# A change to a kernel

A Trainium2 kernel in Tile for eight cores. Each change is traced through the code before it is run; then its result is given, and at the end why.

## The reference

~~~python
import numpy as np
import jax
import jax.numpy as jnp
def _softmax(x, axis=-1):
    return jax.nn.softmax(x, axis=axis)
def _gelu(x):
    return jax.nn.gelu(x, approximate=True)
def _silu(x):
    return jax.nn.silu(x)
def _sigmoid(x):
    return jax.nn.sigmoid(x)
def _layernorm(x, axis=-1, eps=1e-05):
    m = jnp.mean(x, axis=axis, keepdims=True)
    v = jnp.var(x, axis=axis, keepdims=True)
    return (x - m) / jnp.sqrt(v + eps)
def _scatter_add(tgt, idx, src, axis=0):
    return tgt.at[idx].add(src)
def _segment_sum(src, seg, n):
    return jax.ops.segment_sum(src, seg, n)
kernel_name = 'mk_macaron_d1_jaxref_r8_6863ba'
def setup_float32(seed: int=0):
    np.random.seed(seed)
    _w = jnp.asarray
    def _L0_attn_setup():
        import jax, jax.numpy as jnp
        import numpy as np
        D_MODEL, H, DK, DV = (128, 16, 64, 64)
        key = jax.random.key(0)
        ks = jax.random.split(key, 9)
        s = lambda fan_in: 1.0 / np.sqrt(fan_in)
        return {'x': jax.random.normal(ks[0], (2, 256, D_MODEL), dtype=jnp.float32), 'Wq': jax.random.uniform(ks[1], (D_MODEL, H * DK), jnp.float32, -s(D_MODEL), s(D_MODEL)), 'bq': jax.random.uniform(ks[2], (H * DK,), jnp.float32, -s(D_MODEL), s(D_MODEL)), 'Wk': jax.random.uniform(ks[3], (D_MODEL, DK), jnp.float32, -s(D_MODEL), s(D_MODEL)), 'bk': jax.random.uniform(ks[4], (DK,), jnp.float32, -s(D_MODEL), s(D_MODEL)), 'Wv': jax.random.uniform(ks[5], (D_MODEL, DV), jnp.float32, -s(D_MODEL), s(D_MODEL)), 'bv': jax.random.uniform(ks[6], (DV,), jnp.float32, -s(D_MODEL), s(D_MODEL)), 'Wo': jax.random.uniform(ks[7], (H * DV, D_MODEL), jnp.float32, -s(H * DV), s(H * DV)), 'bo': jax.random.uniform(ks[8], (D_MODEL,), jnp.float32, -s(H * DV), s(H * DV))}
    _L0_attn_in = _L0_attn_setup()
    def _L0_ffn_setup():
        import jax, jax.numpy as jnp
        import numpy as np
        K = 2
        key = jax.random.key(0)
        ks = jax.random.split(key, 9)
        B, S, D, O, E = (4, 128, 128, 128, 8)
        sc = 0.02
        return {'x': jax.random.normal(ks[0], (B, S, D), dtype=jnp.float32), 'gate_w': jax.random.normal(ks[1], (D, E), dtype=jnp.float32) * sc, 'gate_b': jax.random.normal(ks[2], (E,), dtype=jnp.float32) * sc, 'w1': jax.random.normal(ks[3], (E, D, O), dtype=jnp.float32) * sc, 'b1': jax.random.normal(ks[4], (E, O), dtype=jnp.float32) * sc, 'w2': jax.random.normal(ks[5], (E, O, O), dtype=jnp.float32) * sc, 'b2': jax.random.normal(ks[6], (E, O), dtype=jnp.float32) * sc, 'w3': jax.random.normal(ks[7], (E, O, O), dtype=jnp.float32) * sc, 'b3': jax.random.normal(ks[8], (E, O), dtype=jnp.float32) * sc}
    _L0_ffn_in = _L0_ffn_setup()
    _d = {'L0_attn_x': _L0_attn_in['x'], 'L0_attn_Wq': _L0_attn_in['Wq'], 'L0_attn_bq': _L0_attn_in['bq'], 'L0_attn_Wk': _L0_attn_in['Wk'], 'L0_attn_bk': _L0_attn_in['bk'], 'L0_attn_Wv': _L0_attn_in['Wv'], 'L0_attn_bv': _L0_attn_in['bv'], 'L0_attn_Wo': _L0_attn_in['Wo'], 'L0_attn_bo': _L0_attn_in['bo'], 'L0_ffn_gate_w': _L0_ffn_in['gate_w'], 'L0_ffn_gate_b': _L0_ffn_in['gate_b'], 'L0_ffn_w1': _L0_ffn_in['w1'], 'L0_ffn_b1': _L0_ffn_in['b1'], 'L0_ffn_w2': _L0_ffn_in['w2'], 'L0_ffn_b2': _L0_ffn_in['b2'], 'L0_ffn_w3': _L0_ffn_in['w3'], 'L0_ffn_b3': _L0_ffn_in['b3']}
    _x0 = _d['L0_attn_x']
    _d['L0_attn_x'] = jax.random.normal(jax.random.fold_in(jax.random.key(0), 1), (8, 512, 128), dtype=_x0.dtype)
    del _x0
    return _d
def reference_float32(L0_attn_x, L0_attn_Wq, L0_attn_bq, L0_attn_Wk, L0_attn_bk, L0_attn_Wv, L0_attn_bv, L0_attn_Wo, L0_attn_bo, L0_ffn_gate_w, L0_ffn_gate_b, L0_ffn_w1, L0_ffn_b1, L0_ffn_w2, L0_ffn_b2, L0_ffn_w3, L0_ffn_b3):
    def _L0_attn_ref(x, Wq, bq, Wk, bk, Wv, bv, Wo, bo):
        import jax, jax.numpy as jnp
        import numpy as np
        D_MODEL, H, DK, DV = (128, 16, 64, 64)
        B, S, _ = x.shape
        q = (x @ Wq + bq).reshape(B, S, H, DK)
        k = x @ Wk + bk
        v = x @ Wv + bv
        scores = jnp.einsum('bshd,btd->bhst', q, k) / np.sqrt(DK).astype(x.dtype)
        w = jax.nn.softmax(scores, axis=-1)
        out = jnp.einsum('bhst,btd->bshd', w, v).reshape(B, S, H * DV)
        return out @ Wo + bo
    def _L0_ffn_ref(x, gate_w, gate_b, w1, b1, w2, b2, w3, b3):
        import jax, jax.numpy as jnp
        import numpy as np
        K = 2
        E = gate_w.shape[-1]
        logits = jnp.einsum('bsd,de->bse', x, gate_w) + gate_b
        probs = jax.nn.softmax(logits, axis=1)
        vals, idx = jax.lax.top_k(probs, K)
        h = jax.nn.relu(jnp.einsum('bsd,edo->ebso', x, w1) + b1[:, None, None, :])
        h = jax.nn.relu(jnp.einsum('ebso,eop->ebsp', h, w2) + b2[:, None, None, :])
        y = jax.nn.relu(jnp.einsum('ebso,eop->ebsp', h, w3) + b3[:, None, None, :])
        onehot = jax.nn.one_hot(idx, E, dtype=x.dtype)
        w_tok = jnp.einsum('bske,bsk->bse', onehot, vals)
        ind = onehot.max(axis=2)
        v = jnp.einsum('ebso,bse->eo', y, w_tok)
        out = jnp.einsum('bse,eo->bso', ind, v)
        return out
    x = L0_attn_x
    x = x + 0.5 * _L0_ffn_ref(_layernorm(x, axis=-1), L0_ffn_gate_w, L0_ffn_gate_b, L0_ffn_w1, L0_ffn_b1, L0_ffn_w2, L0_ffn_b2, L0_ffn_w3, L0_ffn_b3)
    x = x + _L0_attn_ref(_layernorm(x, axis=-1), L0_attn_Wq, L0_attn_bq, L0_attn_Wk, L0_attn_bk, L0_attn_Wv, L0_attn_bv, L0_attn_Wo, L0_attn_bo)
    x = x + 0.5 * _L0_ffn_ref(_layernorm(x, axis=-1), L0_ffn_gate_w, L0_ffn_gate_b, L0_ffn_w1, L0_ffn_b1, L0_ffn_w2, L0_ffn_b2, L0_ffn_w3, L0_ffn_b3)
    return x
_drawn_inputs = setup_float32
def setup_float32(seed=0):
    import zlib
    import numpy as np
    out = dict(_drawn_inputs(seed))
    spreads = {}
    factors = {'L0_attn_Wq': 4.941,
     'L0_attn_bq': 8.0,
     'L0_attn_Wk': 5.005,
     'L0_attn_bk': 64.0,
     'L0_attn_Wv': 2.986,
     'L0_attn_bo': 9.178,
     'L0_ffn_gate_b': 64.0,
     'L0_ffn_w1': 8.0,
     'L0_ffn_b1': 8.0,
     'L0_ffn_w2': 8.0,
     'L0_ffn_b2': 8.0,
     'L0_ffn_w3': 4.378,
     'L0_attn_bv': 4.343}
    for name, (base, spread) in spreads.items():
        noise = np.random.default_rng([zlib.crc32(name.encode()), seed]).standard_normal(out[name].shape)
        drawn = base * np.exp(spread * noise) if base else spread * noise
        out[name] = jnp.asarray(drawn.astype(out[name].dtype))
    for name, factor in factors.items():
        out[name] = (out[name] * factor).astype(out[name].dtype)
    return out
def setup_inputs():
    return {k: jnp.asarray(v).astype(jnp.bfloat16) for k, v in setup_float32(0).items()}
def reference(**inputs):
    out = reference_float32(**{k: v.astype(jnp.float32) for k, v in inputs.items()})
    return jax.tree.map(lambda v: v.astype(jnp.bfloat16), out)
~~~

## The kernel

This version passes the check below. Lines that stand in the diff are not repeated here, as marked.

~~~python
from concourse import mybir
ACT = mybir.ActivationFunctionType
ALU = mybir.AluOpType
AX = mybir.AxisListType
ENG = mybir.EngineType
F32 = mybir.dt.float32
BF = mybir.dt.bfloat16
F16 = mybir.dt.float16
ALL = [list(range(8))]
def input_shard_spec():
    return {"L0_attn_x": (("core_a", "core_b", "hbm"), None, None)}
def kernel(tc, ins, outs):
    nc = tc.nc
# ... lines 14 to 223 stand in the diff
                for u in range(4):
                    pr = g * 4 + u
                    nc.tensor.matmul(qp[:, u, :], wq[:, pr * 128:(pr + 1) * 128], xaT[:, j * 128:(j + 1) * 128], start=True, stop=True)
                qT = rot.tile([128, 4, 128], F16, name="qT")
                nc.vector.tensor_tensor(qT[:], qp[:], biasT[:, 16 + g * 4:20 + g * 4].unsqueeze(2).to_broadcast([128, 4, 128]), ALU.add)
                qTs[i] = qT
            def scores(i, c):
                if c == 0:
                    wts[i] = rot.tile([128, 4, 2, 4, 128], BF, name="wt_att")
                sc = psc.tile([128, 2, 512], F32, name="sc")
                for ab in range(2):
# ... lines 235 to 247 stand in the diff
                av = avs[i, ab]
                rc = rot.tile([128, 4], F32, name="rc")
                nc.vector.reciprocal(rc[:], av[:, :, 64])
                nc.vector.tensor_tensor(ons[i][:, :, ab, :], av[:, :, 0:64], rc[:].unsqueeze(2).to_broadcast([128, 4, 64]), ALU.mult)
            def otr(i):
                ot = pm.tile([128, 4, 128], F16, name="m")
                for u in range(4):
                    nc.tensor.transpose(ot[:, u, :], ons[i][:, u].rearrange("p a d -> p (a d)"), id16[:])
                oT = rot.tile([128, 4, 128], F16, name="oT")
                nc.vector.tensor_copy(oT[:], ot[:])
# ... lines 258 to 335 stand in the diff
~~~

## The check

Each version is built for the chip and then run in the instruction-level simulator with its race detector on. The run must end, and the outputs must be finite and agree with the reference within bounds. A version can fail by a data race, a semaphore race, a deadlock, NaN or inf, wrong values, a read of memory that it has not written, or a refusal by the build. The simulator fills memory that was never written with NaN and refuses most reads of bytes that still belong to an earlier tile. Tile gives a tile its slot at its first write; tiles of one tag take their slots in the order in which the code first writes them, while other ready work may be reordered; a deadlock over slots is found when the kernel is built. The race detector takes semaphore waits and drains, with what follows from them, as order. Queue order serves between TensorE's matmuls and transposes, except in the row-tile case below; on another engine it does not order a compute instruction's write after an earlier compute instruction's read, whatever the distance. It also counts as data races, when nothing orders them, two engines on one PSUM bank and 32-partition quadrant, reads included; two matmuls from different row tiles of one tiling mode into one bank and quadrant; and two Pool instructions in which different Q7 cores both read or both write the same 16 partitions, the cores being counted from each operand's start partition. A wait on an engine's compute instruction covers its earlier compute instructions. Most reads of SBUF or PSUM bytes last written under another tensor's name are refused, padding included.

## Change 1, to the kernel above

~~~diff
--- before.py
+++ after.py
@@ -14,210 +14,265 @@
     out = outs[0]
     I = ins
     with tc.sbuf_pool(name="const", bufs=1) as cst, tc.sbuf_pool(name="work", bufs=1) as wk, tc.sbuf_pool(name="rot", bufs=2) as rot:
+        ve = {n: cst.tile([128, 128], BF, name=f"ve{n}") for n in "ac"}
+        xall = cst.tile([128, 8, 512], BF, name="xall")
+        iall = cst.tile([128, 8, 512], BF, name="iall")
         nc.scalar.preload_act_table_set("natural_log_exp_and_others")
-        x = cst.tile([128, 4, 128], BF, name="x")
-        nc.sync.dma_start(x[:], I["L0_attn_x"].rearrange("b (p j) d -> p (b j) d", j=4))
-        rows = cst.tile([32, 128], BF, name="rows")
-        nc.gpsimd.dma_start(rows[0:8, :], I["L0_ffn_b1"][:, :])
-        nc.gpsimd.dma_start(rows[8:16, :], I["L0_ffn_b2"][:, :])
-        nc.gpsimd.dma_start(rows[16:24, :], I["L0_attn_bq"].rearrange("(r c) -> r c", c=128))
-        w1 = cst.tile([128, 8, 128], BF, name="w1")
-        w2 = cst.tile([128, 8, 128], BF, name="w2")
-        w3 = cst.tile([128, 8, 128], BF, name="w3")
-        gw = cst.tile([128, 8], BF, name="gw")
-        nc.sync.dma_start(w1[:], I["L0_ffn_w1"].rearrange("e d o -> d e o"))
-        nc.sync.dma_start(gw[:], I["L0_ffn_gate_w"][:, :])
-        nc.sync.dma_start(w2[:], I["L0_ffn_w2"].rearrange("e d o -> d e o"))
-        nc.sync.dma_start(w3[:], I["L0_ffn_w3"].rearrange("e d o -> d e o"))
-        nb3 = cst.tile([128, 8, 128], BF, name="nb3")
-        nc.gpsimd.dma_start(nb3[:].rearrange("p e o -> p (e o)"), I["L0_ffn_b3"].rearrange("(a e) o -> a (e o)", a=1).to_broadcast([128, 1024]))
-        b3r = cst.tile([8, 128], BF, name="b3r")
-        nc.gpsimd.dma_start(b3r[:], I["L0_ffn_b3"][:, :])
-        bv = cst.tile([1, 64], BF, name="bv")
-        nc.gpsimd.dma_start(bv[:], I["L0_attn_bv"].rearrange("(a e) -> a e", a=1))
-        bo = cst.tile([1, 128], BF, name="bo")
-        nc.gpsimd.dma_start(bo[:], I["L0_attn_bo"].rearrange("(a e) -> a e", a=1))
-        wk2 = cst.tile([128, 2, 64], BF, name="wk2")
-        nc.sync.dma_start(wk2[:, 0, :], I["L0_attn_Wk"][:, :])
-        wv = cst.tile([128, 64], BF, name="wv")
-        nc.sync.dma_start(wv[:], I["L0_attn_Wv"][:, :])
-        wq = cst.tile([128, 1024], BF, name="wq")
-        nc.sync.dma_start(wq[:], I["L0_attn_Wq"][:, :])
-        wo = cst.tile([128, 8, 128], BF, name="wo")
-        nc.sync.dma_start(wo[:], I["L0_attn_Wo"].rearrange("(c p) o -> p c o", p=128))
-        warm = cst.tile([128, 512], BF, name="warm")
-        nc.vector.memset(warm[:], 0.0)
-        id32 = cst.tile([128, 128], F32, name="id32")
-        nc.gpsimd.memset(id32[:], 1.0)
-        nc.gpsimd.affine_select(out=id32[:], in_=id32[:], compare_op=ALU.is_equal, fill=0.0, base=0, pattern=[[-1, 128]], channel_multiplier=1)
-        id16 = cst.tile([128, 128], F16, name="id16")
-        nc.vector.tensor_copy(id16[:], id32[:])
-        idb = cst.tile([128, 128], BF, name="idb")
-        nc.vector.tensor_copy(idb[:], id32[:])
-        ones = cst.tile([1, 128], BF, name="ones")
-        nc.vector.memset(ones[:], 1.0)
-        onec = cst.tile([128, 1], BF, name="onec")
-        nc.vector.memset(onec[:], 1.0)
-        eps = cst.tile([128, 1], F32, name="eps")
-        nc.vector.memset(eps[:], 1e-5)
-        mask8 = cst.tile([128, 8, 8], BF, name="mask8")
-        nc.gpsimd.memset(mask8[:], 1.0)
-        nc.gpsimd.affine_select(out=mask8[:], in_=mask8[:], compare_op=ALU.is_equal, fill=0.0, base=0, pattern=[[1, 8], [-1, 8]], channel_multiplier=0)
-        nc.gpsimd.tensor_scalar(nb3[:], nb3[:], -1.0, None, ALU.mult)
-        nc.gpsimd.tensor_copy(wk2[:, 1, :], wk2[:, 0, :])
-        biasT = cst.tile([128, 24], F32, name="biasT")
-        def stats(src, st, mv, j):
-            nc.vector.bn_stats(st[:, j, :], src)
-            nc.vector.bn_aggr(mv[:, j, :], st[:, j, :])
-        def rstd_of(rstd, mv, js):
-            nc.scalar.activation(rstd[:, js], mv[:, js, 1], ACT.Ln, bias=eps[:])
-            nc.scalar.activation(rstd[:, js], rstd[:, js], ACT.Exp, scale=-0.5)
-        def ln_tiles(nm):
-            return (wk.tile([128, 4, 6], F32, name=f"st{nm}"), wk.tile([128, 4, 2], F32, name=f"mv{nm}"), wk.tile([128, 4], F32, name=f"rstd{nm}"))
-        def ffn(src, mv, rstd, nm, mid=None):
-            with tc.psum_pool(name=f"pa{nm}", bufs=1) as pa, tc.psum_pool(name=f"pb{nm}", bufs=4) as pb:
-                xn = wk.tile([128, 4, 128], F32, name="xn")
-                hi = wk.tile([128, 4, 128], F16, name="hi")
-                lo = wk.tile([128, 4, 128], F16, name="lo")
-                hT = wk.tile([128, 512], F16, name="hT")
-                lT = wk.tile([128, 512], F16, name="lT")
-                tp = pa.tile([128, 512], F16, name="tp")
-                for j in range(4):
-                    nc.vector.tensor_scalar(hi[:, j, :], src[:, j, :], mv[:, j, 0:1], rstd[:, j:j + 1], ALU.subtract, ALU.mult)
-                    nc.tensor.transpose(tp[:, j * 128:(j + 1) * 128], hi[:, j, :], id16[:])
-                nc.vector.tensor_copy(hT[:], tp[:])
-                for j in range(4):
-                    nc.gpsimd.tensor_scalar(xn[:, j, :], src[:, j, :], mv[:, j, 0:1], rstd[:, j:j + 1], ALU.subtract, ALU.mult)
-                nc.gpsimd.tensor_tensor(lo[:], xn[:], hi[:], ALU.subtract)
-                if mid is not None:
-                    mid()
-                h1 = wk.tile([128, 8, 512], BF, name="h1")
-                h2 = wk.tile([128, 8, 512], BF, name="h2")
-                y = wk.tile([128, 8, 512], BF, name="y")
-                wm = wk.tile([128, 4, 8, 8], BF, name="wm")
-                iT = wk.tile([64, 512], BF, name="iT")
-                ws = wk.tile([8, 1], F32, name="ws")
-                vp = pa.tile([8, 128], F32, name="vp")
-                def layer12(e, layer, eng):
-                    ps = pb.tile([128, 512], F32, name="ps")
-                    w, s_, dst = (w1, None, h1) if layer == 0 else (w2, h1, h2)
-                    nc.tensor.matmul(ps[:], w[:, e, :], hT[:] if layer == 0 else s_[:, e, :], start=True, stop=True)
-                    b = biasT[:, layer * 8 + e:layer * 8 + e + 1]
-                    if eng == "a":
-                        nc.scalar.activation(dst[:, e, :], ps[:], ACT.Relu, bias=b)
-                    else:
-                        nc.vector.tensor_scalar(dst[:, e, :], ps[:], b, 0.0, ALU.add, ALU.max)
-                def layer3(e):
-                    ps = pb.tile([128, 4, 128], F32, name="ps")
-                    for j in range(4):
-                        nc.tensor.matmul(ps[:, j, :], h2[:, e, j * 128:(j + 1) * 128], w3[:, e, :], start=True, stop=True)
-                    nc.vector.tensor_tensor(y[:, e, :].rearrange("p (j o) -> p j o", j=4), ps[:], nb3[:, e, :].unsqueeze(1).to_broadcast([128, 4, 128]), ALU.max)
-                def vmm(e):
-                    for j in range(4):
-                        nc.tensor.matmul(vp[:], wm[:, j, e, :], y[:, e, j * 128:(j + 1) * 128], start=(j == 0 and e == 0), stop=(j == 3 and e == 7))
-                def gate():
-                    tp2 = pa.tile([128, 512], F16, name="tp")
-                    for j in range(4):
-                        nc.tensor.transpose(tp2[:, j * 128:(j + 1) * 128], lo[:, j, :], id16[:])
-                    nc.vector.tensor_copy(lT[:], tp2[:])
-                    lg = pa.tile([8, 512], F32, name="lg")
-                    nc.tensor.matmul(lg[:], gw[:], hT[:], start=True, stop=False)
-                    nc.tensor.matmul(lg[:], gw[:], lT[:], start=False, stop=True)
-                    nmx = wk.tile([8, 1], F32, name="nmx")
-                    nc.vector.tensor_reduce(nmx[:], lg[:], axis=AX.X, op=ALU.max, negate=True)
-                    ex = wk.tile([8, 512], F32, name="ex")
-                    sm = wk.tile([8, 1], F32, name="sm")
-                    nc.scalar.activation(ex[:], lg[:], ACT.Exp, bias=nmx[:], accum_out=sm[:])
-                    rs = wk.tile([8, 1], F32, name="rs")
-                    nc.vector.reciprocal(rs[:], sm[:])
-                    dg = wk.tile([8, 8], F32, name="dg")
-                    nc.vector.tensor_scalar(dg[:], id32[0:8, 0:8], rs[:], None, ALU.mult)
-                    pt = pa.tile([128, 4, 8], F32, name="lg")
-                    for j in range(4):
-                        nc.tensor.matmul(pt[:, j, :], ex[:, j * 128:(j + 1) * 128], dg[:], start=True, stop=True)
-                    t8 = wk.tile([128, 4, 8], F32, name="t8")
-                    for j in range(4):
-                        nc.vector.max(t8[:, j, :], pt[:, j, :])
-                    ind = wk.tile([128, 4, 8], BF, name="ind")
-                    nc.vector.tensor_tensor(ind[:], pt[:], t8[:, :, 1:2].to_broadcast([128, 4, 8]), ALU.is_ge)
-                    wh = wk.tile([128, 4, 8], BF, name="wh")
-                    nc.vector.scalar_tensor_tensor(wh[:], pt[:], 0.5, ind[:], ALU.mult, ALU.mult)
-                    for j in range(4):
-                        nc.gpsimd.tensor_tensor(wm[:, j], mask8[:], wh[:, j, :].unsqueeze(2).to_broadcast([128, 8, 8]), ALU.mult)
-                    indr = wk.tile([128, 4, 8, 8], BF, name="indr")
-                    for j in range(4):
-                        nc.gpsimd.tensor_copy(indr[:, j], ind[:, j, :].unsqueeze(1).to_broadcast([128, 8, 8]))
-                    ip = pa.tile([64, 512], BF, name="tp")
-                    for j in range(4):
-                        nc.tensor.transpose(ip[:, j * 128:(j + 1) * 128], indr[:, j].rearrange("p a b -> p (a b)"), idb[:])
-                    nc.vector.tensor_copy(iT[:], ip[:])
-                    wsp = pa.tile([8, 1], F32, name="lg")
-                    for j in range(4):
-                        nc.tensor.matmul(wsp[:], wh[:, j, :], onec[:], start=j == 0, stop=j == 3)
-                    nc.vector.tensor_copy(ws[:], wsp[:])
-                for i in range(8 + 5):
-                    if i < 8:
-                        layer12(i, 0, "a" if i not in (0, 1) else "v")
-                    if i == 2:
-                        gate()
-                    if 0 <= i - 1 < 8:
-                        layer12(i - 1, 1, "a" if i - 1 != 7 else "v")
-                    if 0 <= i - 2 < 8:
-                        layer3(i - 2)
-                    if 0 <= i - 5 < 8:
-                        vmm(i - 5)
-                vf = wk.tile([8, 128], F32, name="vf")
-                vm = wk.tile([8, 2, 128], BF, name="vm")
-                nc.vector.scalar_tensor_tensor(vf[:], b3r[:], ws[:], vp[:], ALU.mult, ALU.add)
-                nc.vector.tensor_copy(vm[:, 0, :], vf[:])
-                nc.vector.tensor_tensor(vm[:, 1, :], vf[:], vm[:, 0, :], ALU.subtract)
-                ve = wk.tile([64, 2, 128], BF, name=f"ve{nm}")
-                with tc.collective(replica_groups=ALL, shared_outs=[ve[:]], sems=1) as cc:
-                    (recv,) = cc.sems
-                    inc = cc.remote_dma_broadcast_einops(ve[:], vm[:], remote_sem=recv, repeat="R p h f -> S (R p) h f")
-                    cc.wait_inc(recv, inc, acquire=[ve[:]])
-            return iT, ve
-        with tc.psum_pool(name="pz", bufs=1) as pz:
-            wps = pz.tile([128, 512], F32, name="wps")
-            for i in range(8):
-                nc.tensor.matmul(wps[:], warm[:, 0:128], warm[:], start=True, stop=True)
-            bt = pz.tile([128, 24], BF, name="bt")
-            nc.tensor.transpose(bt[:], rows[0:24, :], idb[0:24, 0:24])
-            nc.vector.tensor_copy(biasT[:], bt[:])
-        sta, mva, rstda = ln_tiles("a")
+        with tc.collective(replica_groups=ALL, shared_outs=[ve["a"][:], ve["c"][:], xall[:], iall[:]], sems=4) as cc, \
+                tc.manual_schedule(engines={ENG.PE, ENG.Activation, ENG.DVE, ENG.Pool}):
+            body(tc, nc, I, out, cst, wk, rot, cc, ve, xall, iall)
+def body(tc, nc, I, out, cst, wk, rot, cc, ve, xall, iall):
+    sem = dict(zip("acxi", cc.sems))
+    x = cst.tile([128, 4, 128], BF, name="x")
+    nc.sync.dma_start(x[:], I["L0_attn_x"].rearrange("b (p j) d -> p (b j) d", j=4))
+    rows = cst.tile([32, 128], BF, name="rows")
+    w1 = cst.tile([128, 8, 128], BF, name="w1")
+    w2 = cst.tile([128, 8, 128], BF, name="w2")
+    w3 = cst.tile([128, 8, 128], BF, name="w3")
+    gw = cst.tile([128, 8], BF, name="gw")
+    nb3 = cst.tile([128, 8, 128], BF, name="nb3")
+    b3r = cst.tile([8, 128], BF, name="b3r")
+    bvp = cst.tile([128, 64], BF, name="bvp")
+    bop = cst.tile([128, 128], BF, name="bop")
+    wk2 = cst.tile([128, 2, 64], BF, name="wk2")
+    wv = cst.tile([128, 64], BF, name="wv")
+    wq = cst.tile([128, 1024], BF, name="wq")
+    wo = cst.tile([128, 8, 128], BF, name="wo")
+    nc.sync.dma_start(rows[0:8, :], I["L0_ffn_b1"][:, :])
+    nc.sync.dma_start(rows[8:16, :], I["L0_ffn_b2"][:, :])
+    nc.sync.dma_start(w1[:], I["L0_ffn_w1"].rearrange("e d o -> d e o"))
+    nc.sync.dma_start(rows[16:24, :], I["L0_attn_bq"].rearrange("(r c) -> r c", c=128))
+    nc.sync.dma_start(w2[:], I["L0_ffn_w2"].rearrange("e d o -> d e o"))
+    nc.sync.dma_start(w3[:], I["L0_ffn_w3"].rearrange("e d o -> d e o"))
+    nc.sync.dma_start(nb3[:].rearrange("p e o -> p (e o)"), I["L0_ffn_b3"].rearrange("(a e) o -> a (e o)", a=1).to_broadcast([128, 1024]))
+    nc.sync.dma_start(gw[:], I["L0_ffn_gate_w"][:, :])
+    nc.sync.dma_start(b3r[:], I["L0_ffn_b3"][:, :])
+    nc.sync.dma_start(wk2[:, 0, :], I["L0_attn_Wk"][:, :])
+    nc.sync.dma_start(wk2[:, 1, :], I["L0_attn_Wk"][:, :])
+    nc.sync.dma_start(wv[:], I["L0_attn_Wv"][:, :])
+    nc.sync.dma_start(wq[:], I["L0_attn_Wq"][:, :])
+    nc.sync.dma_start(wo[:], I["L0_attn_Wo"].rearrange("(c p) o -> p c o", p=128))
+    warm = cst.tile([128, 512], BF, name="warm")
+    nc.vector.memset(warm[:], 0.0)
+    eps = cst.tile([128, 1], F32, name="eps")
+    nc.vector.memset(eps[:], 1e-5)
+    onec = cst.tile([128, 1], BF, name="onec")
+    nc.vector.memset(onec[:], 1.0)
+    id32 = cst.tile([128, 128], F32, name="id32")
+    nc.gpsimd.memset(id32[:], 1.0)
+    nc.gpsimd.affine_select(out=id32[:], in_=id32[:], compare_op=ALU.is_equal, fill=0.0, base=0, pattern=[[-1, 128]], channel_multiplier=1)
+    mask8 = cst.tile([128, 8, 8], BF, name="mask8")
+    nc.gpsimd.memset(mask8[:], 1.0)
+    nc.gpsimd.affine_select(out=mask8[:], in_=mask8[:], compare_op=ALU.is_equal, fill=0.0, base=0, pattern=[[1, 8], [-1, 8]], channel_multiplier=0)
+    row0 = cst.tile([128, 128], BF, name="row0")
+    nc.gpsimd.memset(row0[:], 0.0)
+    nc.gpsimd.memset(row0[0:1, :], 1.0)
+    nc.gpsimd.memset(bvp[:], 0.0)
+    nc.gpsimd.memset(bop[:], 0.0)
+    nc.sync.dma_start(bvp[0:1, :], I["L0_attn_bv"].rearrange("(a e) -> a e", a=1))
+    nc.sync.dma_start(bop[0:1, :], I["L0_attn_bo"].rearrange("(a e) -> a e", a=1))
+    id16 = cst.tile([128, 128], F16, name="id16")
+    nc.vector.tensor_copy(id16[:], id32[:])
+    idb = cst.tile([128, 128], BF, name="idb")
+    nc.vector.tensor_copy(idb[:], id32[:])
+    kT = wk.tile([128, 512], F16, name="kT")
+    va = wk.tile([128, 4, 65], F16, name="va")
+    nc.vector.memset(va[:, :, 64:65], 1.0)
+    biasT = cst.tile([128, 24], F32, name="biasT")
+    class LN:
+        def __init__(s, nm):
+            s.st = wk.tile([128, 4, 6], F32, name=f"st{nm}")
+            s.mv = wk.tile([128, 4, 2], F32, name=f"mv{nm}")
+            s.rs = wk.tile([128, 4], F32, name=f"rstd{nm}")
+            s.nm = wk.tile([128, 4], F32, name=f"nmean{nm}")
+        def stats(s, src, j):
+            nc.vector.bn_stats(s.st[:, j, :], src)
+            nc.vector.bn_aggr(s.mv[:, j, :], s.st[:, j, :])
+        def rstd(s, lo, hi):
+            js = slice(lo, hi)
+            nc.scalar.activation(s.rs[:, js], s.mv[:, js, 1], ACT.Ln, bias=eps[:])
+            nc.scalar.activation(s.rs[:, js], s.rs[:, js], ACT.Exp, scale=-0.5)
+        def negm(s, lo, hi):
+            nc.vector.tensor_scalar(s.nm[:, lo:hi], s.mv[:, lo:hi, 0], -1.0, None, ALU.mult)
+        def norm(s, dst, src, j):
+            nc.vector.tensor_scalar(dst, src, s.mv[:, j, 0:1], s.rs[:, j:j + 1], ALU.subtract, ALU.mult)
+        def norm_pool(s, dst, src, j):
+            nc.gpsimd.tensor_scalar(dst, src, s.nm[:, j:j + 1], s.rs[:, j:j + 1], ALU.add, ALU.mult)
+    xn = wk.tile([128, 4, 128], F32, name="xn")
+    hi = wk.tile([128, 4, 128], F16, name="hi")
+    lo = wk.tile([128, 4, 128], F16, name="lo")
+    hT = wk.tile([128, 512], F16, name="hT")
+    lT = wk.tile([128, 512], F16, name="lT")
+    h1 = wk.tile([128, 8, 512], BF, name="h1")
+    h2 = wk.tile([128, 8, 512], BF, name="h2")
+    y = wk.tile([128, 8, 512], BF, name="y")
+    iTs = {n: wk.tile([128, 512], BF, name=f"iT{n}") for n in "ac"}
+    def ffn(nm, pa, pb):
+        iT = iTs[nm]
+        wm = wk.tile([128, 4, 8, 8], BF, name="wm")
+        vp = pa.tile([8, 128], F32, name="vp")
+        G = {}
+        def layer12(e, layer, eng):
+            ps = pb.tile([128, 512], F32, name="ps")
+            w, s_, dst = (w1, None, h1) if layer == 0 else (w2, h1, h2)
+            nc.tensor.matmul(ps[:], w[:, e, :], hT[:] if layer == 0 else s_[:, e, :], start=True, stop=True)
+            b = biasT[:, layer * 8 + e:layer * 8 + e + 1]
+            if eng == "a":
+                nc.scalar.activation(dst[:, e, :], ps[:], ACT.Relu, bias=b)
+            else:
+                nc.vector.tensor_scalar(dst[:, e, :], ps[:], b, 0.0, ALU.add, ALU.max)
+        def layer3(e):
+            ps = pb.tile([128, 4, 128], F32, name="ps")
+            for j in range(4):
+                nc.tensor.matmul(ps[:, j, :], h2[:, e, j * 128:(j + 1) * 128], w3[:, e, :], start=True, stop=True)
+            nc.vector.tensor_tensor(y[:, e, :].rearrange("p (j o) -> p j o", j=4), ps[:], nb3[:, e, :].unsqueeze(1).to_broadcast([128, 4, 128]), ALU.max)
+        def vmm(e):
+            for j in range(4):
+                nc.tensor.matmul(vp[:], wm[:, j, e, :], y[:, e, j * 128:(j + 1) * 128], start=(j == 0 and e == 0), stop=(j == 3 and e == 7))
+        def gate1():
+            nc.gpsimd.tensor_tensor(lo[:], xn[:], hi[:], ALU.subtract)
+        def gate2():
+            tp2 = pa.tile([128, 512], F16, name="tp")
+            for j in range(4):
+                nc.tensor.transpose(tp2[:, j * 128:(j + 1) * 128], lo[:, j, :], id16[:])
+            nc.vector.tensor_copy(lT[:], tp2[:])
+        def gate3():
+            lg = pa.tile([8, 512], F32, name="lg")
+            nc.tensor.matmul(lg[:], gw[:], hT[:], start=True, stop=False)
+            nc.tensor.matmul(lg[:], gw[:], lT[:], start=False, stop=True)
+            nmx = wk.tile([8, 1], F32, name="nmx")
+            nc.vector.tensor_reduce(nmx[:], lg[:], axis=AX.X, op=ALU.max, negate=True)
+            ex = wk.tile([8, 512], F32, name="ex")
+            sm = wk.tile([8, 1], F32, name="sm")
+            nc.scalar.activation(ex[:], lg[:], ACT.Exp, bias=nmx[:], accum_out=sm[:])
+            G["ex"], G["sm"] = ex, sm
+        def gate4():
+            rs = wk.tile([8, 1], F32, name="rs")
+            nc.vector.reciprocal(rs[:], G["sm"][:])
+            dg = wk.tile([8, 8], F32, name="dg")
+            nc.vector.tensor_scalar(dg[:], id32[0:8, 0:8], rs[:], None, ALU.mult)
+            pt = pa.tile([128, 4, 8], F32, name="lg")
+            for j in range(4):
+                nc.tensor.matmul(pt[:, j, :], G["ex"][:, j * 128:(j + 1) * 128], dg[:], start=True, stop=True)
+            t8 = wk.tile([128, 4, 8], F32, name="t8")
+            for j in range(4):
+                nc.vector.max(t8[:, j, :], pt[:, j, :])
+            ind = wk.tile([128, 4, 8], BF, name="ind")
+            nc.vector.tensor_tensor(ind[:], pt[:], t8[:, :, 1:2].to_broadcast([128, 4, 8]), ALU.is_ge)
+            wh = wk.tile([128, 4, 8], BF, name="wh")
+            nc.vector.scalar_tensor_tensor(wh[:], pt[:], 0.5, ind[:], ALU.mult, ALU.mult)
+            for j in range(4):
+                nc.gpsimd.tensor_tensor(wm[:, j], mask8[:], wh[:, j, :].unsqueeze(2).to_broadcast([128, 8, 8]), ALU.mult)
+            indr = wk.tile([128, 4, 16, 8], BF, name="indr")
+            for j in range(4):
+                nc.gpsimd.tensor_copy(indr[:, j], ind[:, j, :].unsqueeze(1).to_broadcast([128, 16, 8]))
+            G["indr"], G["wh"] = indr, wh
+        def gate5():
+            ip = pa.tile([128, 512], BF, name="tp")
+            for j in range(4):
+                nc.tensor.transpose(ip[:, j * 128:(j + 1) * 128], G["indr"][:, j].rearrange("p a b -> p (a b)"), idb[:])
+            nc.vector.tensor_copy(iT[:], ip[:])
+            if nm == "c":
+                cc.remote_dma_broadcast_einops(iall[:], iT[:], remote_sem=sem["i"], repeat="R p f -> S p R f")
+        def wsum():
+            wsp = pa.tile([8, 1], F32, name="lg")
+            for j in range(4):
+                nc.tensor.matmul(wsp[:], G["wh"][:, j, :], onec[:], start=j == 0, stop=j == 3)
+            ws = wk.tile([8, 1], F32, name="ws")
+            nc.vector.tensor_copy(ws[:], wsp[:])
+            G["ws"] = ws
+        gate1()
+        for i in range(10):
+            if i < 8:
+                layer12(i, 0, "a" if i not in (1, 3) else "v")
+            if i == 5:
+                gate3()
+            if 0 <= i - 1 < 8:
+                layer12(i - 1, 1, "a")
+            if 0 <= i - 2 < 8:
+                layer3(i - 2)
+            if i == 4:
+                gate2()
+            if i == 6:
+                gate4()
+            if i == 8:
+                wsum()
+            if i == 9:
+                for e in range(6):
+                    vmm(e)
+                gate5()
+        vmm(6)
+        vmm(7)
+        ws = G["ws"]
+        vf = wk.tile([8, 128], F32, name="vf")
+        vh = wk.tile([8, 128], BF, name=f"vh{nm}")
+        vl = wk.tile([8, 128], BF, name=f"vl{nm}")
+        pat = "R p f -> S (R p) f"
+        nc.vector.scalar_tensor_tensor(vh[:], b3r[:], ws[:], vp[:], ALU.mult, ALU.add)
+        i1 = cc.remote_dma_broadcast_einops(ve[nm][0:64, :], vh[:], remote_sem=sem[nm], repeat=pat)
+        nc.vector.scalar_tensor_tensor(vf[:], b3r[:], ws[:], vp[:], ALU.mult, ALU.add)
+        nc.vector.tensor_tensor(vl[:], vf[:], vh[:], ALU.subtract)
+        i2 = cc.remote_dma_broadcast_einops(ve[nm][64:128, :], vl[:], remote_sem=sem[nm], repeat=pat)
+        return i1 + i2
+    def dummies(t, k, n=512):
+        for _ in range(k):
+            nc.tensor.matmul(t[:, 0:n], warm[:, 0:128], warm[:, 0:n], start=True, stop=True)
+    with tc.psum_pool(name="pa1", bufs=1, reuse_waits="tile") as pa, tc.psum_pool(name="pb1", bufs=4, reuse_waits="tile") as pb:
+        wps = pa.tile([128, 512], F32, name="wps")
+        dummies(wps, 6)
+        bt = pa.tile([128, 24], BF, name="lg")
+        L = LN("a")
+        L.stats(x[:, 0, :], 0)
+        L.stats(x[:, 1, :], 1)
+        L.rstd(0, 2)
+        L.stats(x[:, 2, :], 2)
+        L.stats(x[:, 3, :], 3)
+        L.rstd(2, 4)
+        L.negm(0, 4)
+        tp = pa.tile([128, 512], F16, name="tp")
         for j in range(4):
-            stats(x[:, j, :], sta, mva, j)
-        rstd_of(rstda, mva, slice(0, 4))
-        iT, ve = ffn(x, mva, rstda, "a")
-        x1 = cst.tile([128, 4, 128], F32, name="x1")
-        x2 = cst.tile([128, 4, 128], F32, name="x2")
-        xaT = wk.tile([128, 512], F16, name="xaT")
-        stb, mvb, rstdb = ln_tiles("b")
-        with tc.psum_pool(name="px", bufs=1) as px:
-            xp = px.tile([128, 4, 128], F32, name="xp")
-            nc.tensor.matmul(xp[:].rearrange("p a b -> p (a b)"), idb[:], x[:].rearrange("p a b -> p (a b)"), start=True, stop=True)
-            for j in range(4):
-                for h in range(2):
-                    nc.tensor.matmul(xp[:, j, :], iT[:, j * 128:(j + 1) * 128], ve[:, h, :], start=False, stop=True, skip_group_check=True)
-            for j in range(4):
-                stats(xp[:, j, :], stb, mvb, j)
-            rstd_of(rstdb, mvb, slice(0, 4))
+            L.norm(hi[:, j, :], x[:, j, :], j)
+            L.norm_pool(xn[:, j, :], x[:, j, :], j)
+            nc.tensor.transpose(tp[:, j * 128:(j + 1) * 128], hi[:, j, :], id16[:])
+            if j == 1:
+                nc.scalar.copy(hT[:, 0:256], tp[:, 0:256])
+        nc.tensor.transpose(bt[:], rows[0:24, :], idb[0:24, 0:24])
+        nc.vector.tensor_copy(hT[:, 256:512], tp[:, 256:512])
+        nc.vector.tensor_copy(biasT[:], bt[:])
+        dummies(wps, 2)
+        nc.vector.tensor_scalar(nb3[:], nb3[:], -1.0, None, ALU.mult)
+        inc_a = ffn("a", pa, pb)
+        dummies(wps, 8)
+    with tc.psum_pool(name="px", bufs=1, reuse_waits="tile") as px:
+        acc = px.tile([128, 4, 128], F32, name="acc")
+        accf = acc[:].rearrange("p a b -> p (a b)")
+        nc.tensor.matmul(accf, idb[:], x[:].rearrange("p a b -> p (a b)"), start=True, stop=True)
+        cc.wait_inc(sem["a"], inc_a, acquire=[ve["a"][:]])
+        LC = LN("c")
+        x2 = wk.tile([128, 4, 128], F32, name="x2")
+        with tc.psum_pool(name="psc", bufs=2, reuse_waits="tile") as psc, tc.psum_pool(name="pav", bufs=2, reuse_waits="tile") as pav, \
+                tc.psum_pool(name="pm", bufs=1, reuse_waits="tile") as pm:
+            for j in range(4):
+                nc.tensor.matmul(acc[:, j, :], iTs["a"][:, j * 128:(j + 1) * 128], ve["a"][:], start=False, stop=True, skip_group_check=True)
+            L = LN("b")
             xa = wk.tile([128, 4, 128], F16, name="xa")
-            tp = px.tile([128, 512], F16, name="tpx")
-            for j in range(4):
-                nc.vector.tensor_scalar(xa[:, j, :], xp[:, j, :], mvb[:, j, 0:1], rstdb[:, j:j + 1], ALU.subtract, ALU.mult)
-                nc.tensor.transpose(tp[:, j * 128:(j + 1) * 128], xa[:, j, :], id16[:])
-            nc.vector.tensor_copy(xaT[:], tp[:])
-            nc.scalar.copy(x1[:], xp[:])
-        kT = wk.tile([128, 512], F16, name="kT")
-        va = wk.tile([128, 4, 65], F16, name="va")
-        nc.vector.memset(va[:, :, 64:65], 1.0)
-        stc, mvc, rstdc = ln_tiles("c")
-        with tc.psum_pool(name="psc", bufs=2) as psc, tc.psum_pool(name="pav", bufs=2) as pav, tc.psum_pool(name="pm", bufs=1) as pm, \
-                tc.manual_schedule(engines={ENG.PE, ENG.Activation, ENG.DVE}):
+            xaT = wk.tile([128, 512], F16, name="xaT")
+            L.stats(acc[:, 0, :], 0)
+            L.stats(acc[:, 1, :], 1)
+            L.rstd(0, 2)
+            L.stats(acc[:, 2, :], 2)
+            L.stats(acc[:, 3, :], 3)
+            L.rstd(2, 4)
+            dm = psc.tile([128, 2, 512], F32, name="sc")
+            dummies(dm[:, 0, :], 4)
+            tpa = pav.tile([128, 512], F16, name="av")
+            for j in range(4):
+                L.norm(xa[:, j, :], acc[:, j, :], j)
+                nc.tensor.transpose(tpa[:, j * 128:(j + 1) * 128], xa[:, j, :], id16[:])
+                if j == 1:
+                    nc.scalar.copy(xaT[:, 0:256], tpa[:, 0:256])
             steps = [(j, g) for j in range(4) for g in range(2)]
             qTs, wts, avs, ons, oTs = {}, {}, {}, {}, {}
-            acc = pm.tile([128, 4, 128], F32, name="acc")
             def qproj(i):
                 j, g = steps[i]
                 qp = pm.tile([128, 4, 128], F32, name="m")
@@ -235,13 +290,18 @@
                     pr_ = slice(ab * 64, ab * 64 + 64)
                     nc.tensor.matmul(sc[:, ab, :], kT[pr_, c * 128:(c + 1) * 128], qTs[i][pr_].rearrange("p a b -> p (a b)"), start=True, stop=True)
                 nc.scalar.activation(wts[i][:, c].rearrange("p a h s -> p (a h s)"), sc[:].rearrange("p a s -> p (a s)"), ACT.Exp, scale=0.125)
-            def av_mm(i, ab, us):
-                if us[0] == 0:
+            def av_mm(i, ab, cs=(0, 1, 2, 3)):
+                if cs[0] == 0:
                     avs[i, ab] = pav.tile([128, 4, 65], F32, name="av")
                 av = avs[i, ab]
-                for u in us:
-                    for c in range(4):
-                        nc.tensor.matmul(av[:, u, :], wts[i][:, c, ab, u, :], va[:, c, :], start=c == 0, stop=c == 3)
+                if len(cs) == 4:
+                    for u in range(4):
+                        for c in range(4):
+                            nc.tensor.matmul(av[:, u, :], wts[i][:, c, ab, u, :], va[:, c, :], start=c == 0, stop=c == 3)
+                else:
+                    for c in cs:
+                        for u in range(4):
+                            nc.tensor.matmul(av[:, u, :], wts[i][:, c, ab, u, :], va[:, c, :], start=c == 0, stop=True, skip_group_check=True)
             def norm(i, ab):
                 if ab == 0:
                     ons[i] = rot.tile([128, 4, 2, 64], F16, name="on")
@@ -258,78 +318,97 @@
                 oTs[i] = oT
             def womm(i):
                 j, g = steps[i]
-                if g == 0:
-                    nc.tensor.matmul(acc[:, j, :], ones[:], bo[:], start=True, stop=False)
                 for u in range(4):
-                    nc.tensor.matmul(acc[:, j, :], oTs[i][:, u, :], wo[:, g * 4 + u, :], start=False, stop=(g == 1 and u == 3))
+                    nc.tensor.matmul(acc[:, j, :], oTs[i][:, u, :], wo[:, g * 4 + u, :], start=False, stop=True, skip_group_check=True)
                 if g == 1:
-                    nc.vector.tensor_tensor(x2[:, j, :], acc[:, j, :], x1[:, j, :], ALU.add)
-                    stats(x2[:, j, :], stc, mvc, j)
+                    LC.stats(acc[:, j, :], j)
             kp = pav.tile([128, 512], F32, name="av")
-            nc.tensor.matmul(kp[:], wk2[:].rearrange("p a b -> p (a b)"), xaT[:], start=True, stop=True)
-            nc.scalar.copy(kT[:], kp[:])
+            wk2f = wk2[:].rearrange("p a b -> p (a b)")
+            nc.tensor.matmul(kp[:, 0:256], wk2f, xaT[:, 0:256], start=True, stop=True)
+            nc.scalar.copy(kT[:, 0:256], kp[:, 0:256])
             qproj(0)
+            nc.vector.tensor_copy(xaT[:, 256:512], tpa[:, 256:512])
+            nc.tensor.matmul(kp[:, 256:512], wk2f, xaT[:, 256:512], start=True, stop=True)
+            scores(0, 0)
+            nc.vector.tensor_copy(kT[:, 256:512], kp[:, 256:512])
+            nc.tensor.matmul(accf, row0[:], bop[:].unsqueeze(1).to_broadcast([128, 4, 128]), start=False, stop=True, skip_group_check=True)
             vps = pav.tile([128, 4, 64], F32, name="av")
+            nc.tensor.matmul(vps[:], row0[:], bvp[:].unsqueeze(1).to_broadcast([128, 4, 64]), start=True, stop=True)
             for c in range(4):
-                nc.tensor.matmul(vps[:, c, :], ones[:], bv[:], start=True, stop=False)
-                nc.tensor.matmul(vps[:, c, :], xaT[:, c * 128:(c + 1) * 128], wv[:], start=False, stop=True)
+                nc.tensor.matmul(vps[:, c, :], xaT[:, c * 128:(c + 1) * 128], wv[:], start=False, stop=True, skip_group_check=True)
             nc.vector.tensor_copy(va[:, :, 0:64], vps[:])
             n = len(steps)
-            for i in range(n + 1):
-                if i < n:
+            for i in range(n):
+                if i > 0:
                     scores(i, 0)
                 if i >= 2:
                     otr(i - 2)
                 if i >= 1:
-                    av_mm(i - 1, 0, (0, 1, 2, 3))
+                    av_mm(i - 1, 0)
                     norm(i - 1, 0)
-                if i < n:
-                    scores(i, 1)
+                scores(i, 1)
                 if i >= 2:
                     womm(i - 2)
                 if i + 1 < n:
                     qproj(i + 1)
-                if i < n:
-                    scores(i, 2)
+                scores(i, 2)
                 if i >= 1:
-                    av_mm(i - 1, 1, (0, 1, 2, 3))
+                    av_mm(i - 1, 1)
                     norm(i - 1, 1)
-                if i < n:
-                    scores(i, 3)
-                if i == 7:
-                    rstd_of(rstdc, mvc, slice(0, 3))
-            otr(n - 1)
-            womm(n - 1)
-            rstd_of(rstdc, mvc, slice(3, 4))
-        xs = wk.tile([128, 512], BF, name="xs")
-        xall = wk.tile([128, 8, 512], BF, name="xall")
-        iall = wk.tile([64, 8, 512], BF, name="iall")
-        def send(dst, src, pat):
-            with tc.collective(replica_groups=ALL, shared_outs=[dst], sems=1) as cc:
-                (recv,) = cc.sems
-                inc = cc.remote_dma_broadcast_einops(dst, src, remote_sem=recv, repeat=pat)
-                cc.wait_inc(recv, inc, acquire=[dst])
-        def mid():
+                scores(i, 3)
+            i = n - 1
+            LC.rstd(0, 3)
+            LC.negm(0, 3)
+            av_mm(i, 0, (0, 1, 2))
+            otr(i - 1)
+            av_mm(i, 1, (0, 1, 2))
+            for j in range(3):
+                LC.norm(hi[:, j, :], acc[:, j, :], j)
+            nc.scalar.copy(x2[:, 0:3, :], acc[:, 0:3, :])
+            for j in range(3):
+                LC.norm_pool(xn[:, j, :], x2[:, j, :], j)
+            womm(i - 1)
+            av_mm(i, 0, (3,))
+            norm(i, 0)
+            av_mm(i, 1, (3,))
+            norm(i, 1)
+            tp = pm.tile([128, 512], F16, name="m")
+            for j in range(3):
+                nc.tensor.transpose(tp[:, j * 128:(j + 1) * 128], hi[:, j, :], id16[:])
+            nc.scalar.copy(hT[:, 0:384], tp[:, 0:384])
+            otr(i)
+            womm(i)
+            LC.rstd(3, 4)
+            LC.negm(3, 4)
+            LC.norm(hi[:, 3, :], acc[:, 3, :], 3)
+            nc.scalar.copy(x2[:, 3, :], acc[:, 3, :])
+            LC.norm_pool(xn[:, 3, :], x2[:, 3, :], 3)
+            tp3 = pm.tile([128, 128], F16, name="m")
+            nc.tensor.transpose(tp3[:], hi[:, 3, :], id16[:])
+            nc.vector.tensor_copy(hT[:, 384:512], tp3[:])
+            dm = psc.tile([128, 2, 512], F32, name="sc")
+            dummies(dm[:, 0, :], 2)
+        with tc.psum_pool(name="pa2", bufs=1, reuse_waits="tile") as pa, tc.psum_pool(name="pb2", bufs=4, reuse_waits="tile") as pb:
+            xs = wk.tile([128, 512], BF, name="xs")
             nc.gpsimd.tensor_copy(xs[:], x2[:].rearrange("p a b -> p (a b)"))
-            send(xall[:], xs[:], "R p f -> S p R f")
-        iT, ve = ffn(x2, mvc, rstdc, "c", mid)
-        send(iall[:], iT[:], "R p f -> S p R f")
-        ob = wk.tile([128, 8, 512], BF, name="ob")
-        ov = out.rearrange("b (p j) d -> p b (j d)", j=4)
-        with tc.psum_pool(name="pf", bufs=1) as pf:
-            fps = []
-            for b in range(8):
-                fp = pf.tile([128, 4, 128], F32, name=f"fp{b}")
-                nc.tensor.matmul(fp[:].rearrange("p a b -> p (a b)"), idb[:], xall[:, b, :], start=True, stop=True)
-                fps.append(fp)
-            for b in range(8):
-                fp = fps[b]
-                for j in range(4):
-                    for h in range(2):
-                        nc.tensor.matmul(fp[:, j, :], iall[:, b, j * 128:(j + 1) * 128], ve[:, h, :], start=False, stop=True, skip_group_check=True)
-                src = fp[:].rearrange("p a b -> p (a b)")
-                if b % 2 == 0:
-                    nc.scalar.copy(ob[:, b, :], src)
-                else:
-                    nc.vector.tensor_copy(ob[:, b, :], src)
-                nc.sync.dma_start(ov[:, b, :], ob[:, b, :])
+            cc.remote_dma_broadcast_einops(xall[:], xs[:], remote_sem=sem["x"], repeat="R p f -> S p R f")
+            inc_c = ffn("c", pa, pb)
+    ob = wk.tile([128, 8, 512], BF, name="ob")
+    ov = out.rearrange("b (p j) d -> p b (j d)", j=4)
+    with tc.psum_pool(name="pf", bufs=1, reuse_waits="tile") as pf:
+        cc.wait_inc(sem["x"], 16, acquire=[xall[:]])
+        cc.wait_inc(sem["i"], 16, acquire=[iall[:]])
+        cc.wait_inc(sem["c"], inc_c, acquire=[ve["c"][:]])
+        fps = [pf.tile([128, 4, 128], F32, name=f"fp{b}") for b in range(8)]
+        for b in range(8):
+            nc.tensor.matmul(fps[b][:].rearrange("p a b -> p (a b)"), idb[:], xall[:, b, :], start=True, stop=True)
+        for b in range(8):
+            fp = fps[b]
+            for j in range(4):
+                nc.tensor.matmul(fp[:, j, :], iall[:, b, j * 128:(j + 1) * 128], ve["c"][:], start=False, stop=True, skip_group_check=True)
+            src = fp[:].rearrange("p a b -> p (a b)")
+            if b % 2 == 0:
+                nc.scalar.copy(ob[:, b, :], src)
+            else:
+                nc.vector.tensor_copy(ob[:, b, :], src)
+            nc.sync.dma_start(ov[:, b, :], ob[:, b, :])
~~~

### Trace

1. Hunks in order.
- Hunk 1 (head): `ve`, `xall` and `iall` become const tiles. One `tc.collective(... sems=4)` wraps everything, and `manual_schedule` now includes Pool. Loads move to `nc.sync`. New tiles are `row0`, `bvp`, `bop`, and `nmean*`. `iT` becomes `[128,512]` and `indr` becomes `[128,4,16,8]`. The gate is split into gate1 to gate5, `vm` into `vh`/`vl`. Pools are `pa1`/`pb1`/`px`. The residual now lives in PSUM tile `acc`.
- Hunk 2: `av_mm(i, ab, cs)` gains a c-outer branch, on tag `av`.
- Hunk 3 (tail): `womm` accumulates straight into `acc`. kT and xaT are done in halves, bias enters by `row0`, and the drain of step 7 is split by c. `x`, `i` and `c` semaphores are waited at the end.

2. PSUM banks. `pa1` has tags `wps`, `lg`, `tp`, `vp`, 4 banks, and `pb1` has 4: 8 in all. The next stage holds `acc` 1, `psc` 2 x 2 = 4, `pav` 2, `pm` 1: 8. Then `acc` 1, `pa2` 3 (`vp`, `tp`, `lg`) and `pb2` 4: 8. `pf` opens after `px` closes and has 8. This fits exactly.

3. Can a slot wait for something later in the text? Tag `lg`: `bt` is read by `biasT` before gate3 writes `lg` (i = 5). The Exp reads `lg` before gate4 writes `pt` (i = 6), and `wh` has read `pt` before `wsum` (i = 8). Tag `tp`: `hT` is copied before gate2, and `lT` before gate5. Tag `av`: `tpa` is slot 0 and `kp` slot 1. The second `xaT` copy, which frees `tpa`, stands before `vps`. The second `kT` copy stands before `av_mm(0, 0)`. In the drain, (7,0) and (7,1) hold both slots, and (6,0), (6,1) were normed in iteration 7. Tag `m`: qp, ot, tp, ot, tp3 are each copied out before the next. The rot tag `wt_att` at i = 2 takes slot 0, last read by `av_mm(0, 1)` in iteration 1. Every release precedes its reuse, so no cycle.

4. Are new names filled before being read? `row0` is memset whole, then row 0 to 1.0. `bvp` and `bop` are memset whole, then row 0 is loaded, so the K = 128 contraction gives exactly the bias in every output row. `rows[0:24]` is covered by three loads. `nm` is written by `negm` before `norm_pool`, and `add` of the negative mean equals the old subtract. The Pool operands `xn`, `lo`, `x2`, `xs` are in SBUF; none is in PSUM, which the Trainium skill forbids to GpSimd ("PSUM — Partial Sum Buffer"). This closes.

5. Does the `[128,128]` form of `ve` still give hi + lo? `vh` lands at rows 8R+p of `ve[0:64]`, and `vl` at rows 64+8R+p. `indr` repeats the eight experts 16 times, so `iT` row 8r+e carries the indicator of e for r = 0..15. One K = 128 matmul sums both halves over all eight ranks. `vl` is `vf - vh`, with `vf` recomputed in fp32. Values match the old pair of matmuls.

6. `acc`: the matmul `accf ... start=True` writes all 512 columns and sets every bit. Everything later uses `start=False`: ve, the `bop` matmul, womm. LN "b" has read `acc` through all four `L.norm` lines before the `bop` add. `LC.stats(acc[:, j, :], j)` comes after u = 3 of g = 1. No later `start=True` enters that bank, so the sum stays intact.

7. The semaphore counts: `inc_a` and `inc_c` are returned sums `i1 + i2`. For `x` and `i` a literal 16 stands where the old code used the returned `inc`. Whether 16 equals that return for eight senders is decided inside the builder call, and no printed line shows it. This remains open, not a finding.

8. `vps`: one `start=True` matmul covers all 256 columns through `bvp[:].unsqueeze(1).to_broadcast(...)`. Then c = 0..3 each add with `start=False`. Bits are set everywhere once, so the four adds accumulate. Correct.

9. `av_mm`, the full branch: `for u` outer, `for c` inner. u = 0 starts, then adds c = 1, 2, 3 and is complete before u = 1's start clears the bank's bits. The data of u = 0 stays; only bits go. Correct for i = 0..6.

10. `av_mm`, the split branch, used for i = 7 with `cs = (0, 1, 2)`:
`for c in cs: for u in range(4): nc.tensor.matmul(av[:, u, :], ..., start=c == 0, stop=True, skip_group_check=True)`.
The tile `[128, 4, 65]` F32 is 1040 bytes, in one 2 KiB bank, and every matmul writes all 128 partitions. Question: do four starts in one bank survive until c = 1? The Trainium skill ("PSUM — Partial Sum Buffer") states that a `first_mm` matmul clears the written bits of the whole bank on the quadrants it writes, and that a matmul without it overwrites where the bit is clear.
By hand: c=0,u=0 sets bits on columns 0–64. c=0,u=1 clears them and sets 65–129. u=2 clears those and sets 130–194. u=3 clears those and sets 195–259. Only u = 3's bits remain.
c=1,u=0, start=False: bits clear, so c=0's partial is overwritten. The same happens for u = 1 and u = 2; u = 3 adds. c=2 adds to all four, and c=3 (`cs = (3,)`, where `cs[0] == 0` is false, so the same tile) adds to all four.
Final: u = 0, 1, 2 hold c = 1..3 only; u = 3 holds all. `skip_group_check=True` asks to skip the group check, so nothing there reports the loss.

11. Does it cancel in the division? Column 64 loses c = 0 too, so `norm(7, ab)` gives a finite softmax over 384 of 512 keys. Both ab = 0 and 1 are hit, so 6 of 16 heads for the queries of j = 3 are wrong. Size: Wq scaled by 4.941 and Wk by 5.005 give q and k of spread near 2.9, so scores over 8 spread near 8. The softmax is peaked, and in about a quarter of rows the dominant key lies in the lost chunk. The error enters `acc[:, 3, :]` via `womm(7)`, then LN "c", the top-2 indicators and the output. It is not rounding.

12. The rest of the drain: `LC.rstd(0, 3)` follows `womm(5)` (j = 2, g = 1) in iteration 7. The normalised `hi[:, 0:3]` reads columns that `womm(6)` and `womm(7)` (j = 3) never touch. The shared bank is ordered by Tile's bank tracking. `hT` is filled 0–383 and 384–511 before `ffn("c")`. This closes.

13. Weighing: the lost c = 0 partials occur on every schedule, because the PE order in that loop is fixed. They give finite numbers, so no NaN. The literal 16 is only an open question. The forecast is a run that ends with wrong values in a quarter of the tokens, reaching the others through the shared FFN sum.

Verdict before the run: it gives wrong values (chance of passing: 5 in 100).

### Result

The version gave wrong values.

~~~text
AssertionError: relative error 6.463043e-02 > 2e-2
assert 0.0646304295361966 < 0.02
~~~

## Trying a fix

Step 10 found this fault: in the split branch of `av_mm`, `start=c == 0` for u = 1, 2, 3 clears earlier written bits. The message's relative error 6.463043e-02, above the bound 2e-2, is consistent with the c = 0 partials lost in (7, 0) and (7, 1).

~~~diff
--- before.py
+++ after.py
@@ -300,7 +300,9 @@
                             nc.tensor.matmul(av[:, u, :], wts[i][:, c, ab, u, :], va[:, c, :], start=c == 0, stop=c == 3)
                 else:
+                    if cs[0] == 0:
+                        nc.tensor.matmul(av[:].rearrange("p u d -> p (u d)"), warm[:, 0:128], warm[:, 0:260], start=True, stop=True)
                     for c in cs:
                         for u in range(4):
-                            nc.tensor.matmul(av[:, u, :], wts[i][:, c, ab, u, :], va[:, c, :], start=c == 0, stop=True, skip_group_check=True)
+                            nc.tensor.matmul(av[:, u, :], wts[i][:, c, ab, u, :], va[:, c, :], start=False, stop=True, skip_group_check=True)
             def norm(i, ab):
                 if ab == 0:
~~~

One matmul of zeros from `warm` writes all 4 x 65 = 260 columns and sets their bits; the sixteen matmuls of each `av` tile then only add, over both calls. The tile still fits one bank, no slot or tag is added, and TensorE keeps this order. `vps` and `acc` already use the same form. The remaining risk is a second wrong value hidden by the first, but the other sums and the counts of 16 hold when recounted. Chance of passing: 90 in 100.

The patched version passed the check.

The pass confirms that, with this patch, the values come within the bound; the patched version was not run on a chip. The patch cures the fault: both calls of the split branch now only add onto zeros. It gives up nothing of the change and costs one more matmul per `av` tile of step 7. The start flag's own condition in that loop is another place to mend. The literal 16 stayed as it was.

## Why change 1 failed

The deciding rule is the Trainium skill's, on the page "PSUM — Partial Sum Buffer": a starting matmul clears the written bits of its whole bank over the quadrants it writes, and a later one without the flag overwrites where the bit is clear. The old loop, kept as the full branch, finishes each u before the next start, which protected these sums. The page gives this clearing as measured on trn2, so a chip would be harmed too.

The trace in hindsight. The forecast of wrong values was right, and by the real cause. Step 10 decided it, and step 11 showed that the division does not hide the loss. Step 11's size of the error was an estimate, not run.

Step 7's open doubt about the literal 16 closes by a settled fact: a `repeat=` push into SBUF tiles such as `xall` and `iall` adds 2 per sender, 16 from eight. The patched version keeps that literal and passes, so it was no second fault.

To carry over. When a loop over accumulation groups that share a PSUM bank and quadrant is turned so that the groups interleave, check that no start flag falls there between another group's first and last matmul, and that each group's first matmul without the flag finds its written bits clear or zeros beneath it.
